# A change to a kernel

A Trainium2 kernel in Tile for eight cores. Each change is traced through the code before it is run; then its result is given, and at the end why.

## The inputs

From the reference program:

~~~python
kernel_name = 'mk_seq_preln_d2_jaxref_r8_d94889'
~~~

The reference program's inputs, by name, type and shape, before any split over the cores:

~~~text
L0_attn_x: bfloat16 [8, 256, 128]
L0_attn_Wq: bfloat16 [1024, 128]
L0_attn_Wk: bfloat16 [1024, 128]
L0_attn_Wv: bfloat16 [2048, 128]
L0_attn_Wb: bfloat16 [16, 128]
L0_attn_Wa: bfloat16 [16, 128]
L0_attn_A_log: bfloat16 [16]
L0_attn_dt_bias: bfloat16 [16]
L0_attn_Wo: bfloat16 [128, 2048]
L0_attn_conv_q: bfloat16 [1024, 4]
L0_attn_conv_k: bfloat16 [1024, 4]
L0_attn_conv_v: bfloat16 [2048, 4]
L0_ffn_weight: bfloat16 [128, 128]
L1_attn_wq: bfloat16 [128, 128]
L1_attn_wk: bfloat16 [32, 128]
L1_attn_wv: bfloat16 [32, 128]
L1_attn_wo: bfloat16 [128, 128]
L1_ffn_Wr: bfloat16 [8, 128]
L1_ffn_Wg: bfloat16 [8, 512, 128]
L1_ffn_Wu: bfloat16 [8, 512, 128]
L1_ffn_Wd: bfloat16 [8, 128, 512]
~~~

## The kernel

This version passes the check below.

~~~python
import ml_dtypes
import numpy as np
from concourse import mybir
from concourse.kernels.custom_comms.mesh import tile_mesh_allgather_device, tile_mesh_alltoall_device
import concourse.bass as bass
F32 = mybir.dt.float32
BF = mybir.dt.bfloat16
HF = mybir.dt.float16
ALU = mybir.AluOpType
ACTF = mybir.ActivationFunctionType
AX = mybir.AxisListType
ET = mybir.EngineType
ALL = [list(range(8))]
CORES = ("core_a", "core_b", "hbm")
NEG = -30000.0
def input_shard_spec():
    return {
        "L0_attn_x": (CORES, None, None),
        "L0_attn_Wq": (CORES, None),
        "L0_attn_Wk": (CORES, None),
        "L0_attn_Wv": (CORES, None),
        "L0_attn_Wb": (CORES, None),
        "L0_attn_Wa": (CORES, None),
        "L0_attn_A_log": (CORES,),
        "L0_attn_dt_bias": (CORES,),
        "L0_attn_Wo": (None, CORES),
        "L0_attn_conv_q": (CORES, None),
        "L0_attn_conv_k": (CORES, None),
        "L0_attn_conv_v": (CORES, None),
        "L1_ffn_Wg": (CORES, None, None),
        "L1_ffn_Wu": (CORES, None, None),
        "L1_ffn_Wd": (CORES, None, None),
    }
def _constants():
    p = np.arange(128)
    same = (p[:, None] // 64) == (p[None, :] // 64)
    t = p % 64
    c = {}
    ident = np.eye(128)
    ident64 = (t[:, None] == np.arange(64)[None, :]).astype(float)
    bt = (same & (t[:, None] <= t[None, :])).astype(float)
    bt2 = (same & (t[:, None] > t[None, :])).astype(float)
    ones64 = same.astype(float)
    m1 = (t[:, None] > np.arange(64)[None, :]).astype(float)
    m2 = (t[:, None] <= np.arange(64)[None, :]).astype(float)
    mneg = np.where(np.arange(64)[None, :] < t[:, None], NEG, 0.0)
    lv1 = np.where((t[:, None] % 2 == 1) & (np.arange(64)[None, :] == t[:, None] - 1), -1.0, 0.0)
    lv = []
    for m in (2, 4, 8, 16, 32):
        cols = np.arange(64)
        odd = cols[(cols // m) % 2 == 1]
        lv.append(((t[:, None] // m) == (odd[None, :] // m - 1)).astype(np.uint8))
    cu = np.repeat(np.concatenate(lv, 1), 2, axis=1)
    hones = np.stack([(p < 64), (p >= 64)], 1).astype(float)
    onesc = np.full((128, 1), 1.0 / 128)
    causq = np.where(p[None, :] > p[:, None], NEG, 0.0)
    kmask = np.stack([((p // 8) % 4 == m) for m in range(4)], 1).astype(float)
    gmask = np.stack([((p // 32) == g) for g in range(4)], 1).astype(float) * (8.0 ** -0.5)
    parts = [
        ("ident", ident), ("ident64", ident64), ("bt", bt), ("bt2", bt2), ("m1", m1), ("m2", m2),
        ("mneg", mneg), ("lv1", np.repeat(lv1, 2, axis=1)), ("identp", np.repeat(ident64, 2, axis=1)), ("hones", hones), ("onesc", onesc), ("causq", causq),
    ]
    off, arrs, o = {}, [], 0
    for n, a in parts:
        if a.shape[1] % 2:
            a = np.concatenate([a, np.zeros((128, 1))], 1)
        off[n] = (o, a.shape[1])
        o += a.shape[1]
        arrs.append(a)
    cb = np.concatenate(arrs, 1).astype(ml_dtypes.bfloat16)
    cf = np.concatenate([bt, ones64, kmask, gmask], 1).astype(np.float32)
    offf = {"bt": (0, 128), "ones64": (128, 128), "kmask": (256, 4), "gmask": (260, 4)}
    ch = np.concatenate([ident, ident64], 1).astype(np.float16)
    return cb, off, cf, offf, ch, cu
def bcm(ap, n):
    s = list(ap.shape)
    return ap.unsqueeze(len(s)).broadcast_to(s + [n])
def bci(ap, n):
    s = list(ap.shape)
    return ap.unsqueeze(1).broadcast_to([s[0], n] + s[1:])
def kernel(tc, ins, outs):
    nc = tc.nc
    V, S, G, T, SY = nc.vector, nc.scalar, nc.gpsimd, nc.tensor, nc.sync
    out = outs[0]
    cb_np, offb, cf_np, offf, ch_np, cu_np = _constants()
    NCB = offb["causq"][0]
    cb_d = nc.inline_tensor(cb_np, name="cbt")
    cf_d = nc.inline_tensor(cf_np, name="cft")
    cu_d = nc.inline_tensor(cu_np, name="cut")
    ch_d = nc.inline_tensor(ch_np, name="cht")
    with tc.sbuf_pool(name="sb", bufs=1) as sb, tc.tile_pool(name="wk", bufs=2) as wk:
        pcm = [tc.tile_pool(name="ps", bufs=4, space=bass.MemoryType.PSUM)]
        pool = [pcm[0].__enter__(), ("ps", 4), ("po", 4)]
        def ps(name="ps", dt=F32, k=1):
            tag, bufs = pool[k]
            return pool[0].tile([128, 512 if dt == F32 else 1024], dt, name=name, tag=tag, bufs=bufs)
        def psb(name="psb"):
            return ps(name, BF)
        def psh(name="psh"):
            return ps(name, HF)
        def po_(name="po"):
            return ps(name, F32, 2)
        share = {"P0": "XT", "P1": "WT", "YA": "VKQ1", "dst": "VKQ2", "qg": "kh0", "kx": "kh1", "T0": "VKQ3"}
        for g in range(4):
            share.update({
                          "dg%d" % g: "QD%d" % g, "T1_%d" % g: "KQT%d" % g, "rg%d" % g: "LL%d" % g, "hh%d" % g: "LM%d" % g, "ue%d" % g: "X%d" % g, "acc": "GL0", "egn": "x2p"})
        def t_(shape, dt, name):
            return sb.tile(shape, dt, name=name, tag=share.get(name, name))
        S.preload_act_table_set("natural_log_exp_and_others")
        x_sb = t_([128, 2, 128], BF, "x_sb")
        SY.dma_start(out=x_sb[:], in_=ins["L0_attn_x"][0].rearrange("(i p) d -> p i d", p=128))
        cw = t_([128, 4, 4], BF, "cw")
        S.dma_start(out=cw[:, 2:4, :], in_=ins["L0_attn_conv_v"].rearrange("(i p) d -> p i d", p=128))
        S.dma_start(out=cw[:, 1, :], in_=ins["L0_attn_conv_k"][:, :])
        S.dma_start(out=cw[:, 0, :], in_=ins["L0_attn_conv_q"][:, :])
        wn = t_([128, 4, 128], BF, "wn")
        S.dma_start(out=wn[:, 2:4, :], in_=ins["L0_attn_Wv"].rearrange("(i p) d -> p i d", p=128))
        ch = t_([128, 192], HF, "ch")
        SY.dma_start(out=ch[:], in_=ch_d[:, :])
        SY.dma_start(out=wn[:, 0, :], in_=ins["L0_attn_Wq"][:, :])
        S.dma_start(out=wn[:, 1, :], in_=ins["L0_attn_Wk"][:, :])
        cb = t_([128, cb_np.shape[1]], BF, "cb")
        S.dma_start(out=cb[:, 0:NCB], in_=cb_d[:, 0:NCB])
        lab = t_([4, 128], BF, "lab")
        SY.dma_start(out=lab[0:2, :], in_=ins["L0_attn_Wa"][:, :])
        SY.dma_start(out=lab[2:4, :], in_=ins["L0_attn_Wb"][:, :])
        cf = t_([128, cf_np.shape[1]], F32, "cf")
        SY.dma_start(out=cf[:], in_=cf_d[:, :])
        hc = t_([128, 2], BF, "hc")
        for h in range(2):
            SY.dma_start(out=hc[64 * h:64 * h + 64, 0:1], in_=ins["L0_attn_A_log"][h:h + 1].unsqueeze(0).broadcast_to([64, 1]))
            SY.dma_start(out=hc[64 * h:64 * h + 64, 1:2], in_=ins["L0_attn_dt_bias"][h:h + 1].unsqueeze(0).broadcast_to([64, 1]))
        identh = ch[:, 0:128]
        ident64h = ch[:, 128:192]
        def CB(n):
            o, w = offb[n]
            return cb[:, o:o + w]
        def CF(n):
            o, w = offf[n]
            return cf[:, o:o + w]
        ident = CB("ident")
        ident64 = CB("ident64")
        cu = t_([128, 320], mybir.dt.uint8, "cu")
        SY.dma_start(out=cu[:], in_=cu_d[:, :])
        SY.dma_start(out=cb[:, NCB:], in_=cb_d[:, NCB:])
        egn = t_([128, 2, 4, 128], BF, "egn")
        SY.dma_start(out=egn[:, 0], in_=ins["L1_ffn_Wg"][0].rearrange("(i p) d -> p i d", p=128))
        SY.dma_start(out=egn[:, 1], in_=ins["L1_ffn_Wu"][0].rearrange("(i p) d -> p i d", p=128))
        edn = t_([128, 512], BF, "edn")
        SY.dma_start(out=edn[:], in_=ins["L1_ffn_Wd"][0])
        won = t_([128, 256], BF, "won")
        SY.dma_start(out=won[:], in_=ins["L0_attn_Wo"][:, :])
        ffw = t_([128, 128], BF, "ffw")
        SY.dma_start(out=ffw[:], in_=ins["L0_ffn_weight"][:, :])
        aw = t_([128, 2, 128], BF, "aw")
        SY.dma_start(out=aw[:, 0, :], in_=ins["L1_attn_wq"][:, :])
        SY.dma_start(out=aw[:, 1, :], in_=ins["L1_attn_wo"][:, :])
        akv = t_([64, 128], BF, "akv")
        SY.dma_start(out=akv[0:32, :], in_=ins["L1_attn_wk"][:, :])
        SY.dma_start(out=akv[32:64, :], in_=ins["L1_attn_wv"][:, :])
        wr = t_([8, 128], BF, "wr")
        SY.dma_start(out=wr[:], in_=ins["L1_ffn_Wr"][:, :])
        lnlast, lnact = [None], [None]
        def layernorm(src, name, dt=HF):
            sl = src if isinstance(src, list) else [src[:, i, :] for i in range(2)]
            st = wk.tile([128, 2, 6], F32, name=name + "st")
            mv = wk.tile([128, 2, 2], F32, name=name + "mv")
            rs = wk.tile([128, 2], F32, name=name + "rs")
            xn = t_([128, 2, 128], dt, name + "xn")
            for i in range(2):
                V.bn_stats(out=st[:, i, :], in_=sl[i])
                V.bn_aggr(out=mv[:, i, :], in_=st[:, i, :])
            V.tensor_scalar(rs[:], mv[:, :, 1], 1e-5, None, ALU.add)
            S.activation(rs[:], rs[:], ACTF.Ln)
            lnact[0] = S.activation(rs[:], rs[:], ACTF.Exp, scale=-0.5)
            for i in range(2):
                lnlast[0] = V.tensor_scalar(xn[:, i, :], sl[i], mv[:, i, 0:1], rs[:, i:i + 1], ALU.subtract, ALU.mult)
            return xn
        trl = [None]
        def transp2(xn, name):
            pt = psh(name + "pt")
            xT = t_([128, 256], HF, name + "xT")
            for i in range(2):
                trl[0] = T.transpose(pt[:, 128 * i:128 * i + 128], xn[:, i, :], identh)
            V.tensor_copy(xT[:], pt[:, 0:256])
            return xT
        VKQ = [t_([128, 8, 256], HF, "VKQ%d" % g) for g in range(4)]
        def conv_pe(g, n2, hold):
            pv = (po_ if n2 % 2 else ps)("pv")
            hold.append(pv)
            for u in range(2):
                n = 8 * g + 2 * n2 + u
                b, c = n // 4, n % 4
                for j in range(4):
                    for h in range(2):
                        T.matmul(pv[64 * h:64 * h + 64, 256 * u:256 * u + 256], XT[:, b, 1 + j + 64 * c:65 + j + 64 * c],
                                 WT[:, j, h, :], start=(j == 0), stop=(j == 3))
        si = [None]
        def conv_act(g, n2, hold):
            si[0] = S.activation(VKQ[g][:, 2 * n2:2 * n2 + 2, :], hold[n2][:].rearrange("p (n c) -> p n c", n=2), ACTF.Silu)
        def conv(g):
            hold = []
            for n2 in range(4):
                conv_pe(g, n2, hold)
                with tc.issue_after(di.ins):
                    conv_act(g, n2, hold)
                if n2 == 3:
                    norm(g)
                yield
        DDs, QD, GD = [None] * 4, [None] * 4, [None] * 4
        def decaymats(g):
            gs = slice(8 * g, 8 * g + 8)
            lam = wk.tile([128, 2, 8, 64], HF, name="lam")
            V.tensor_tensor(lam[:, 0], bcm(lab16[:, 0, gs], 64), bci(CB("m1"), 8), ALU.mult)
            V.tensor_tensor(lam[:, 1], bcm(lab16[:, 0, gs], 64), bci(CB("m2"), 8), ALU.mult)
            DL = t_([128, 4, 64, 2], HF, "DL%d" % g)
            DM = t_([128, 8, 64], HF, "DM%d" % g)
            DDs[g] = (DL, DM)
            ii = None
            for k in range(2):
                pd = (po_ if k else ps)("pd")
                T.matmul(pd[:], CB("bt") if k == 0 else CB("bt2"), lam[:, k], start=True, stop=False)
                rhs = bcm(lab16[:, 1, gs], 64) if k == 0 else bci(CB("mneg"), 8)
                T.matmul(pd[:], ident, rhs, start=False, stop=True)
                if k == 0:
                    S.activation(DL[:].rearrange("p a s b -> p a b s"), pd[:].rearrange("p (a b s) -> p a b s", b=2, s=64), ACTF.Exp)
                else:
                    ii = S.activation(DM[:].rearrange("p n s -> p (n s)"), pd[:], ACTF.Exp)
            return ii
        def decaydiag(g):
            gs = slice(8 * g, 8 * g + 8)
            QD[g] = t_([128, 8, 64], HF, "QD%d" % g)
            G.tensor_tensor(QD[g][:], bcm(ex[:, 0, gs], 64), bci(ident64, 8), ALU.mult)
        XT = t_([128, 8, 260], HF, "XT")
        WT = t_([128, 4, 2, 256], HF, "WT")
        mine = t_([128, 260], HF, "mine")
        cwf = t_([128, 4, 4], F32, "cwf")
        wabT = t_([128, 2, 2], BF, "wabT")
        dgs = [t_([128, 4, 128], BF, "dg%d" % i) for i in range(4)]
        with tc.manual_schedule(engines={ET.PE, ET.DVE, ET.Activation}):
            G.memset(mine[:, 0:4], 0.0)
            xn = layernorm(x_sb, "l1")
            pt = psh("pt0")
            for i in range(2):
                trl[0] = T.transpose(pt[:, 128 * i:128 * i + 128], xn[:, i, :], identh)
            V.tensor_copy(mine[:, 4:260], pt[:, 0:256])
            V.tensor_copy(cwf[:], cw[:])
            for i in (2, 3, 1, 0):
                V.tensor_tensor(dgs[i][:], bcm(cwf[:, i, :], 128), bci(identh, 4), ALU.mult)
                pw = ps("pw")
                T.matmul(pw[:], wn[:, i, :], dgs[i][:].rearrange("p j o -> p (j o)"), start=True, stop=True)
                if i >= 2:
                    S.copy(WT[:, :, i - 2, 0:128], pw[:].rearrange("p (j o) -> p j o", j=4))
                else:
                    lo = 192 if i == 0 else 128
                    S.copy(WT[:, :, :, lo:lo + 64], pw[:].rearrange("p (j h o) -> p j h o", j=4, h=2))
            pt = psb("ptab")
            T.transpose(pt[:, 0:4], lab[:], ident[0:4, 0:4])
            V.tensor_copy(wabT[:].rearrange("p h k -> p k h"), pt[:, 0:4].rearrange("p (k h) -> p k h", k=2))
            tile_mesh_allgather_device(tc, XT[:], mine[:], "R p f -> S p R f", replica_groups=ALL)
            pab = ps("pab")
            for n in range(32):
                b, c = n // 4, n % 4
                for h in range(2):
                    T.matmul(pab[64 * h:64 * h + 64, 2 * n:2 * n + 2], XT[:, b, 4 + 64 * c:68 + 64 * c], wabT[:, h, :], start=True, stop=True)
            hcf = t_([128, 2], F32, "hcf")
            V.tensor_copy(hcf[:], hc[:])
            nA = t_([128, 1], F32, "nA")
            S.activation(nA[:], hcf[:, 0:1], ACTF.Exp)
            V.tensor_scalar(nA[:], nA[:], -1.0, None, ALU.mult)
            zz = t_([128, 2, 32], F32, "zz")
            pabv = pab[:, 0:64].rearrange("p (n k) -> p k n", k=2)
            V.tensor_scalar(zz[:, 0, :], pabv[:, 0, :], hcf[:, 1:2], None, ALU.add)
            V.tensor_scalar(zz[:, 1, :], pabv[:, 1, :], -1.0, None, ALU.mult)
            za = t_([128, 2, 32], F32, "za")
            V.scalar_tensor_tensor(za[:], zz[:], -1.0, zz[:], ALU.mult, ALU.min)
            S.activation(za[:], za[:], ACTF.Exp)
            S.activation(za[:], za[:], ACTF.Ln, bias=1.0)
            sp = t_([128, 2, 32], F32, "sp")
            V.scalar_tensor_tensor(sp[:], zz[:], 0.0, za[:], ALU.max, ALU.add)
            la = t_([128, 32], F32, "la")
            V.tensor_scalar(la[:], sp[:, 0, :], nA[:, 0:1], None, ALU.mult)
            lnb = t_([128, 32], F32, "lnb")
            V.tensor_scalar(lnb[:], sp[:, 1, :], -1.0, float(np.log(2.0)), ALU.mult, ALU.add)
            lab16 = t_([128, 2, 32], HF, "lab16")
            V.tensor_scalar(lab16[:, 0, :], la[:], -60000.0, None, ALU.max)
            V.tensor_scalar(lab16[:, 1, :], lnb[:], -60000.0, None, ALU.max)
            pg = ps("pg")
            gg = t_([128, 2, 32], F32, "gg")
            ex = t_([128, 4, 32], F32, "ex")
            hold = []
            conv_pe(0, 0, hold)
            conv_pe(0, 1, hold)
            T.matmul(pg[:, 0:32], CF("bt"), la[:], start=True, stop=True)
            T.matmul(pg[:, 32:64], CF("ones64"), la[:], start=True, stop=True)
            V.tensor_copy(gg[:].rearrange("p a n -> p (a n)"), pg[:, 0:64])
            V.tensor_copy(ex[:, 0, :], gg[:, 0, :])
            V.tensor_tensor(ex[:, 1, :], gg[:, 0, :], lnb[:], ALU.add)
            V.tensor_tensor(ex[:, 2, :], gg[:, 1, :], gg[:, 0, :], ALU.subtract)
            V.tensor_copy(ex[:, 3, :], gg[:, 1, :])
            S.activation(ex[:], ex[:], ACTF.Exp)
            decaydiag(0)
            decaydiag(1)
            conv_act(0, 0, hold)
            conv_act(0, 1, hold)
            for i in (2, 3):
                conv_pe(0, i, hold)
                conv_act(0, i, hold)
            hold = []
            for g in range(4):
                di = decaymats(g)
                conv_pe(1, g, hold)
            for g in range(4):
                conv_act(1, g, hold)
        woT = t_([128, 2, 128], BF, "woT")
        src = t_([128, 8, 2, 128], HF, "src")
        HS = [slice(0, 64), slice(64, 128)]
        I32 = mybir.dt.int32
        def rsqrt8(y, x, g):
            a = wk.tile([128, 8], F32, name="rsa")
            V.tensor_scalar(y.bitcast(I32), x.bitcast(I32), 1, None, ALU.logical_shift_right)
            V.tensor_scalar(y.bitcast(I32), y.bitcast(I32), -1.0, float(0x5F3759DF), ALU.mult, ALU.add)
            for _ in range(2):
                V.tensor_tensor(a[:], y, y, ALU.mult)
                V.scalar_tensor_tensor(a[:], a[:], -0.5, x, ALU.mult, ALU.mult)
                V.scalar_tensor_tensor(y, a[:], 1.5, y, ALU.add, ALU.mult)
        norms = [None] * 4
        lbi = [None]
        LBS = [t_([128, 4, 2, 64, 2], HF, "LB%d" % g) for g in range(4)]
        for g in range(4):
            G.memset(LBS[g][:], 0.0)
        def norm(g):
            gs = slice(8 * g, 8 * g + 8)
            vk = VKQ[g]
            sq = t_([128, 8, 64], BF, "sq%d" % g)
            V.tensor_tensor(sq[:], vk[:, :, 128:192], vk[:, :, 128:192], ALU.mult)
            ssk = t_([128, 8], F32, "ssk%d" % g)
            V.reduce_sum(out=ssk[:], in_=sq[:], axis=AX.X)
            rk = t_([128, 3, 8], F32, "rk%d" % g)
            V.tensor_scalar(ssk[:], ssk[:], 1e-12, None, ALU.max)
            rsqrt8(rk[:, 0, :], ssk[:], g)
            kh = t_([128, 8, 64], HF, "kh%d" % g)
            ksl = vk[:, :, 128:192]
            V.tensor_tensor(kh[:], ksl, bcm(rk[:, 0, :], 64), ALU.mult)
            V.scalar_tensor_tensor(rk[:, 1, :], rk[:, 0, :], -1.0, ex[:, 1, gs], ALU.mult, ALU.mult)
            V.tensor_tensor(rk[:, 2, :], rk[:, 0, :], ex[:, 2, gs], ALU.mult)
            norms[g] = (kh, rk)
        def qa_step(g, QAT):
            pq = po_("pqa")
            for u in range(8):
                for hs in HS:
                    mm(pq[hs, 64 * u:64 * u + 64], VKQ[g][hs, u, 192:256], QD[g][hs, u, :], start=True, stop=True)
            S.copy(QAT[:].rearrange("p n t -> p (n t)"), pq[:])
        lastmm = [None]
        def mm(*args, **kw):
            lastmm[0] = T.matmul(*args, **kw)
        def chain(g):
            gs = slice(8 * g, 8 * g + 8)
            vk = VKQ[g]
            DL, DM = DDs[g]
            kh, rk = norms[g]
            ksl = vk[:, :, 128:192]
            yield
            KQT = t_([128, 8, 2, 64], HF, "KQT%d" % g)
            pt = psh("ptk")
            for u in range(8):
                for hs in HS:
                    T.transpose(pt[hs, 128 * u + 64:128 * u + 128], vk[hs, u, 192:256], ident64h[hs, :])
            for u in range(8):
                for hs in HS:
                    T.transpose(pt[hs, 128 * u:128 * u + 64], kh[hs, u, :], ident64h[hs, :])
            V.tensor_copy(KQT[:].rearrange("p n k t -> p (n k t)"), pt[:])
            yield
            LM = t_([128, 8, 64], HF, "LM%d" % g)
            GL = t_([128, 4, 64, 2], HF, "GL%d" % g)
            GM = t_([128, 8, 64], HF, "GM%d" % g)
            QAT = t_([128, 8, 64], HF, "QAT%d" % g)
            for q in range(2):
                pk = (po_ if q else ps)("pk")
                for u in range(4):
                    for hs in HS:
                        mm(pk[hs, 128 * u:128 * u + 128], KQT[hs, 4 * q + u, 0, :], KQT[hs, 4 * q + u, :, :], start=True, stop=True)
                pkv = pk[:].rearrange("p (a b k t) -> p k a b t", a=2, b=2, k=2)
                S.copy(GL[:, 2 * q:2 * q + 2].rearrange("p a t b -> p a b t"), pkv[:, 0])
                S.copy(GM[:, 4 * q:4 * q + 4].rearrange("p (a b) t -> p a b t", b=2), pkv[:, 1])
            LL = t_([128, 4, 64, 2], HF, "LL%d" % g)
            V.tensor_tensor(LL[:], GL[:], DL[:], ALU.mult)
            LB = LBS[g]
            for h in range(2):
                lbi[0] = G.tensor_copy(LB[HS[h], :, h].rearrange("p a t b -> p a (t b)"), LL[HS[h]].rearrange("p a t b -> p a (t b)"))
            qa_step(g, QAT)
            yield
            Z = t_([128, 4, 64, 2], HF, "Z%d" % g)
            X = t_([128, 4, 64, 2], HF, "X%d" % g)
            def fl(t):
                return t[:].rearrange("p a t b -> p a (t b)")
            def f32(t):
                return t[:].rearrange("p a t b -> p (a t b)").bitcast(F32)
            V.tensor_tensor(fl(X), fl(LL), bci(CB("lv1"), 4), ALU.mult)
            V.tensor_tensor(fl(X), fl(X), bci(CB("identp"), 4), ALU.add)
            V.transpose(f32(Z), f32(X))
            yield
            for lev, m in enumerate((2, 4, 8, 16, 32)):
                zq = Z[:].rearrange("p a (q two m) b -> p a q two (m b)", two=2, m=m)[:, :, :, 1, :]
                zodd = Z[:].rearrange("p a (q two m) b -> p b a q two m", two=2, m=m)[:, :, :, :, 1, :]
                pV = po_("pV")
                for u in range(8):
                    if m == 2:
                        for hs in HS:
                            mm(pV[hs, 32 * u:32 * u + 32], LL[hs, u // 2, :, u % 2], zodd[hs, u % 2, u // 2], start=True, stop=True)
                    else:
                        mm(pV[:, 32 * u:32 * u + 32], LB[:, u // 2, :, :, u % 2], zodd[:, u % 2, u // 2], start=True, stop=True)
                Vs = wk.tile([128, 8, 32], HF, name="Vs%d" % g)
                S.mul(Vs[:].rearrange("p n j -> p (n j)"), pV[:, 0:256], -1.0)
                yield
                pZ = ps("pZ")
                pZv = pZ[:, 0:256].rearrange("p (a j b) -> p a j b", a=4, b=2)
                for u in range(8):
                    for hs in HS:
                        mm(pZv[hs, u // 2, :, u % 2], X[hs, u // 2, :, u % 2], Vs[hs, u, :], start=True, stop=True)
                V.copy_predicated(zq, bci(cu[:, 64 * lev:64 * lev + 64].rearrange("p (q x) -> p q x", x=2 * m), 4), pZ[:, 0:256].rearrange("p (a q x) -> p a q x", a=4, x=2 * m))
                if m < 32:
                    V.transpose(f32(X), f32(Z))
                yield
            kb = t_([128, 8, 64], HF, "kb%d" % g)
            kd = t_([128, 8, 64], HF, "kd%d" % g)
            G.tensor_tensor(kb[:], ksl, bcm(rk[:, 1, :], 64), ALU.mult)
            G.tensor_tensor(kd[:], ksl, bcm(rk[:, 2, :], 64), ALU.mult)
            qsq = t_([128, 8, 64], BF, "qsq%d" % g)
            with tc.issue_after(lbi[0].ins):
                G.tensor_tensor(LM[:], GM[:], DM[:], ALU.mult)
                G.tensor_tensor(qsq[:], KQT[:, :, 1, :], KQT[:, :, 1, :], ALU.mult)
            yield
            WK = t_([128, 8, 64], HF, "WK%d" % g)
            pW = ps("pW")
            for u in range(8):
                for hs in HS:
                    mm(pW[hs, 64 * u:64 * u + 64], kb[hs, u, :], Z[hs, u // 2, :, u % 2], start=True, stop=True)
            S.copy(WK[:].rearrange("p n t -> p (n t)"), pW[:])
            yield
            SS = None
            OT = osq = None
            pend, stage = [], []
            def out_a():
                if not pend:
                    return
                hf, OT, osq = pend.pop(0)
                pR = ps("pR")
                for bb in range(2):
                    for h in range(2):
                        mm(pR[:, 2 * bb + h:2 * bb + h + 1], osq[:, h, bb, :], CB("onesc")[:, 0:1], start=True, stop=True)
                    mm(pR[:, 4 + 2 * bb:6 + 2 * bb], qsq[:, 4 * bb + 2 * hf:4 * bb + 2 * hf + 2, :], CB("hones"), start=True, stop=True)
                rr = wk.tile([128, 2, 4], F32, name="rr%d" % g)
                V.tensor_scalar(rr[:, 1, :], pR[:, 4:8], 1e-12, 1e-6, ALU.max, ALU.mult)
                V.tensor_tensor(rr[:, 0, :], rr[:, 1, :], pR[:, 0:4], ALU.add)
                S.activation(rr[:, 0, :], rr[:, 0, :], ACTF.Ln)
                S.activation(rr[:, 0, :], rr[:, 0, :], ACTF.Exp, scale=-0.5)
                stage.append((hf, OT, rr))
            def out_b():
                if not stage:
                    return
                hf, OT, rr = stage.pop(0)
                pP = ps("pP")
                for bb in range(2):
                    for h in range(2):
                        mm(pP[:, 256 * bb + 128 * h:256 * bb + 128 * h + 128], OT[:, h, bb, :], woT[:, h, :], start=True, stop=True)
                for bb in range(2):
                    tmp = wk.tile([128, 128], F32, name="ptmp%d" % g)
                    S.mul(tmp[:], pP[:, 256 * bb:256 * bb + 128], rr[:, 0, 2 * bb:2 * bb + 1])
                    V.scalar_tensor_tensor(src[:, 2 * g + bb, hf, :], pP[:, 256 * bb + 128:256 * bb + 256], rr[:, 0, 2 * bb + 1:2 * bb + 2], tmp[:], ALU.mult, ALU.add)
            for c in range(4):
                if 0 < c < 3:
                    SA = wk.tile([128, 2, 128], F32, name="SA%d" % g, bufs=1)
                    G.tensor_tensor(SA[:], SS[:], bcm(ex[:, 3, gs].rearrange("p (b c) -> p b c", c=4)[:, :, c], 128), ALU.mult)
                U = wk.tile([128, 2, 128], HF, name="U%d" % g)
                pU = ps("pU")
                for bb in range(2):
                    for hs in HS:
                        mm(pU[hs, 128 * bb:128 * bb + 128], Z[hs, 2 * bb + c // 2, :, c % 2], vk[hs, 4 * bb + c, 0:128], start=True, stop=(c == 0))
                    if c > 0:
                        for hs in HS:
                            mm(pU[hs, 128 * bb:128 * bb + 128], WK[hs, 4 * bb + c, :], SS[hs, bb, :], start=False, stop=True)
                V.tensor_copy(U[:].rearrange("p b d -> p (b d)"), pU[:, 0:256])
                yield
                S2 = None
                if c < 3:
                    S2 = wk.tile([128, 2, 128], HF, name="S2%d" % g)
                    pS = ps("pS")
                    for bb in range(2):
                        for hs in HS:
                            mm(pS[hs, 128 * bb:128 * bb + 128], kd[hs, 4 * bb + c, :], U[hs, bb, :], start=True, stop=True)
                    if c == 0:
                        S.copy(S2[:].rearrange("p b d -> p (b d)"), pS[:, 0:256])
                    else:
                        V.tensor_tensor(S2[:].rearrange("p b d -> p (b d)"), pS[:, 0:256], SA[:].rearrange("p b d -> p (b d)"), ALU.add)
                yield
                if c % 2 == 0:
                    pO = [po_("pO0"), po_("pO1")]
                    OT = wk.tile([128, 2, 2, 128], HF, name="OT%d" % g)
                    osq = wk.tile([128, 2, 2, 128], BF, name="osq%d" % g)
                for h in range(2):
                    hs = HS[h]
                    for bb in range(2):
                        o = 128 * bb + 64 * (c % 2)
                        mm(pO[h][:, o:o + 64], U[hs, bb, :], LM[hs, 4 * bb + c, :], start=True, stop=(c == 0))
                        if c > 0:
                            mm(pO[h][:, o:o + 64], SS[hs, bb, :], QAT[hs, 4 * bb + c, :], start=False, stop=True)
                SS = S2
                if c % 2 == 1:
                    hf = c // 2
                    for h in range(2):
                        V.tensor_copy(OT[:, h].rearrange("p b t -> p (b t)"), pO[h][:, 0:256])
                        S.activation(osq[:, h].rearrange("p b t -> p (b t)"), pO[h][:, 0:256], ACTF.Square)
                    pend.append((hf, OT, osq))
                if c >= 2:
                    yield
                    out_a()
                    if c == 3:
                        yield
                        out_b()
                        yield
                        out_a()
                        yield
                        out_b()
                yield
        def extra():
            pt = psb("ptwo")
            for h in range(2):
                T.transpose(pt[:, 128 * h:128 * h + 128], won[:, 128 * h:128 * h + 128], ident)
            V.tensor_copy(woT[:].rearrange("p h d -> p (h d)"), pt[:, 0:256])
            yield
            for k in range(2):
                pt = psb("pte")
                for i in range(4):
                    T.transpose(pt[:, 128 * i:128 * i + 128], egn[:, k, i, :], ident)
                V.tensor_copy(emine[:, 512 * k:512 * k + 512], pt[:, 0:512])
                yield
            pt = psb("pte")
            for i in range(4):
                T.transpose(pt[:, 128 * i:128 * i + 128], edn[:, 128 * i:128 * i + 128], ident)
            V.tensor_copy(emine[:, 1024:1536], pt[:, 0:512])
        emine = t_([128, 1536], BF, "emine")
        EW = t_([128, 8, 1536], BF, "EW")
        norm(0)
        norm(1)
        decaydiag(2)
        decaydiag(3)
        late = [conv(2), conv(3)]
        ex_ = extra()
        acts = {"2": late[0], "3": late[1], "x": ex_}
        for i, k in enumerate("abcd"):
            acts[k] = chain(i)
        with tc.manual_schedule(engines={ET.PE}):
            for k in "":
                next(acts[k], None)
        for k in "2222a3333abxabcxabcdxabcdxabcdabcdt":
            if k == "t":
                with tc.issue_after(si[0].ins):
                    S.preload_act_table_set("natural_log_exp_and_others")
            else:
                next(acts[k], None)
        live = [acts[k] for k in "abcd"]
        while live:
            live = [c for c in live if next(c, c) is None]
        tile_mesh_allgather_device(tc, EW[:], emine[:], "R p f -> S p R f", replica_groups=ALL)
        dst = t_([128, 8, 256], HF, "dst")
        tile_mesh_alltoall_device(tc, dst[:], src[:].rearrange("p b i d -> p b (i d)"), replica_groups=ALL)
        pcm[0].__exit__(None, None, None)
        pcm[0] = tc.tile_pool(name="ps2", bufs=8, space=bass.MemoryType.PSUM)
        pool[:] = [pcm[0].__enter__(), ("ps", 6), ("po", 2)]
        sgn = t_([128, 128], BF, "sgn")
        S.sign(sgn[:], ffw[:])
        pt = psb("ptf")
        T.transpose(pt[:, 0:128], sgn[:], ident)
        sgT = t_([128, 128], HF, "sgT")
        S.copy(sgT[:], pt[:, 0:128])
        awT = t_([128, 2, 128], BF, "awT")
        pt = psb("pta")
        for i in range(2):
            T.transpose(pt[:, 128 * i:128 * i + 128], aw[:, i, :], ident)
        T.transpose(pt[:, 256:320], akv[:], ident[0:64, 0:64])
        T.transpose(pt[:, 320:328], wr[:], ident[0:8, 0:8])
        S.copy(awT[:].rearrange("p i d -> p (i d)"), pt[:, 0:256])
        kvT = t_([128, 64], HF, "kvT")
        S.copy(kvT[:], pt[:, 256:320])
        wrT = t_([128, 8], BF, "wrT")
        S.copy(wrT[:], pt[:, 320:328])
        wkrep = t_([128, 4, 4, 8], BF, "wkrep")
        G.tensor_copy(wkrep[:], kvT[:, 0:32].rearrange("p (g d) -> p g d", g=4).unsqueeze(2).broadcast_to([128, 4, 4, 8]))
        def warm(n, after):
            dm = ps("dm")
            with tc.issue_after(after.ins):
                for k in range(n):
                    T.matmul(dm[:, 0:128], ident, ident, start=True, stop=True)
        pxs = []
        for i in range(2):
            px = ps("px")
            T.matmul(px[:, 0:128], ident, x_sb[:, i, :], start=True, stop=False)
            for r in range(8):
                T.matmul(px[:, 0:128], ident, dst[:, r, 128 * i:128 * i + 128], start=False, stop=(r == 7))
            pxs.append(px)
        x1 = t_([128, 2, 128], F32, "x1")
        for i in range(2):
            S.copy(x1[:, i, :], pxs[i][:, 0:128])
        xT2 = transp2(layernorm([p[:, 0:128] for p in pxs], "l2"), "l2")
        pf = ps("pf")
        for i in range(2):
            pe = T.matmul(pf[:, 128 * i:128 * i + 128], xT2[:, 128 * i:128 * i + 128], sgT[:], start=True, stop=True)
        x2 = t_([128, 2, 128], F32, "x2")
        warm(22, pe)
        V.tensor_tensor(x2[:].rearrange("p i d -> p (i d)"), pf[:, 0:256], x1[:].rearrange("p i d -> p (i d)"), ALU.add)
        xT3 = transp2(layernorm(x2, "l3"), "l3")
        warm(4, trl[0])
        pq = ps("pq")
        pkk = ps("pkk")
        T.matmul(pq[:, 0:256], awT[:, 0, :], xT3[:], start=True, stop=True)
        T.matmul(pkk[:, 0:256], wkrep[:].rearrange("p g m d -> p (g m d)"), xT3[:], start=True, stop=True)
        pvv = ps("pvv")
        for i in range(2):
            T.matmul(pvv[:, 32 * i:32 * i + 32], xT3[:, 128 * i:128 * i + 128], kvT[:, 32:64], start=True, stop=True)
        qg = t_([128, 4, 256], HF, "qg")
        kx = t_([128, 4, 256], HF, "kx")
        S.mul(qg[:, 0, :], pq[:, 0:256], CF("gmask")[:, 0:1])
        for g in range(4):
            if g == 3:
                k3 = S.mul(kx[:, g, :], pkk[:, 0:256], CF("kmask")[:, g:g + 1])
            else:
                V.tensor_scalar(kx[:, g, :], pkk[:, 0:256], CF("kmask")[:, g:g + 1], None, ALU.mult)
        for g in range(1, 4):
            with tc.issue_after(k3.ins):
                S.mul(qg[:, g, :], pq[:, 0:256], CF("gmask")[:, g:g + 1])
        va = t_([128, 2, 4, 9], HF, "va")
        G.memset(va[:], 1.0)
        V.tensor_copy(va[:, :, :, 0:8], pvv[:, 0:64].rearrange("p (i g d) -> p i g d", i=2, g=4))
        nm = t_([128, 4, 12], F32, "nm")
        P0 = t_([128, 16, 128], HF, "P0")
        P1 = t_([128, 16, 256], HF, "P1")
        T0 = t_([128, 16, 128], HF, "T0")
        T1 = [t_([128, 4, 2, 128], HF, "T1_%d" % g) for g in range(4)]
        def scores(g):
            p0 = ps("sc")
            T.matmul(p0[:], ident, bci(CB("causq"), 4), start=True, stop=False)
            T.matmul(p0[:], qg[:, g, 0:128], kx[:, :, 0:128], start=False, stop=True)
            V.tensor_reduce(out=nm[:, g, 0:4], in_=p0[:].rearrange("p (m k) -> p m k", m=4), axis=AX.X, op=ALU.max, negate=True)
            for m in range(4):
                h = 4 * g + m
                S.activation(P0[:, h, :], p0[:, 128 * m:128 * m + 128], ACTF.Exp, bias=nm[:, g, m:m + 1])
            for m2 in range(2):
                p1 = ps("sc")
                T.matmul(p1[:], qg[:, g, 128:256], kx[:, 2 * m2:2 * m2 + 2, :], start=True, stop=False)
                T.matmul(p1[:].rearrange("p (m k) -> p m k", m=2)[:, :, 128:256], ident, bci(CB("causq"), 2), start=False, stop=True)
                V.tensor_reduce(out=nm[:, g, 4 + 2 * m2:6 + 2 * m2], in_=p1[:].rearrange("p (m k) -> p m k", m=2), axis=AX.X, op=ALU.max, negate=True)
                for u in range(2):
                    h = 4 * g + 2 * m2 + u
                    S.activation(P1[:, h, :], p1[:, 256 * u:256 * u + 256], ACTF.Exp, bias=nm[:, g, 4 + 2 * m2 + u:5 + 2 * m2 + u])
        def flips(g):
            pt = ps("ptp", HF, 2)
            for m in range(4):
                T.transpose(pt[:, 128 * m:128 * m + 128], P0[:, 4 * g + m, :], identh)
            V.tensor_copy(T0[:, 4 * g:4 * g + 4].rearrange("p h q -> p (h q)"), pt[:, 0:512])
            pt = ps("ptp", HF, 2)
            for m in range(4):
                for k in range(2):
                    T.transpose(pt[:, 256 * m + 128 * k:256 * m + 128 * k + 128], P1[:, 4 * g + m, 128 * k:128 * k + 128], identh)
            t1 = T1[g][:].rearrange("p h k q -> p (h k q)")
            if g == 3:
                S.copy(t1[:, 512:1024], pt[:, 512:1024])
                V.tensor_copy(t1[:, 0:512], pt[:, 0:512])
            else:
                V.tensor_copy(t1, pt[:])
        scores(0)
        for g in range(4):
            if g < 3:
                scores(g + 1)
            flips(g)
        rd = t_([128, 2, 16], F32, "rd")
        ctx = t_([128, 2, 128], HF, "ctx")
        for i in range(2):
            pc = ps("pc")
            for h in range(16):
                g = h // 4
                if i == 0:
                    T.matmul(pc[:, 9 * h:9 * h + 9], T0[:, h, :], va[:, 0, g, :], start=True, stop=True)
                else:
                    for k in range(2):
                        T.matmul(pc[:, 9 * h:9 * h + 9], T1[g][:, h % 4, k, :], va[:, k, g, :], start=(k == 0), stop=(k == 1))
            pcv = pc[:, 0:144].rearrange("p (h e) -> p h e", e=9)
            V.reciprocal(rd[:, i, :], pcv[:, :, 8])
            V.tensor_tensor(ctx[:, i, :].rearrange("p (h d) -> p h d", d=8), pcv[:, :, 0:8], bcm(rd[:, i, :], 8), ALU.mult)
        cT = transp2(ctx, "ctx")
        po = ps("po")
        for i in range(2):
            pe = T.matmul(po[:, 128 * i:128 * i + 128], cT[:, 128 * i:128 * i + 128], awT[:, 1, :], start=True, stop=True)
        x3 = t_([128, 2, 128], F32, "x3")
        warm(10, pe)
        V.tensor_tensor(x3[:].rearrange("p i d -> p (i d)"), po[:, 0:256], x2[:].rearrange("p i d -> p (i d)"), ALU.add)
        x3h = t_([128, 2, 128], HF, "x3h")
        G.tensor_copy(x3h[:], x3[:])
        x4n = layernorm(x3, "l4")
        x3T = t_([128, 256], HF, "x3T")
        pt = ps("x3pt", HF, 2)
        for i in range(2):
            tp = T.transpose(pt[:, 128 * i:128 * i + 128], x3h[:, i, :], identh)
        with tc.issue_after(lnact[0].ins):
            S.copy(x3T[:], pt[:, 0:256])
        warm(10, tp)
        xT4 = transp2(x4n, "l4")
        warm(5, trl[0])
        px3 = ps("px3", F32, 2)
        for i in range(2):
            T.matmul(px3[:, 128 * i:128 * i + 128], x3T[:].rearrange("p (t i) -> p i t", i=2)[:, i, :], identh, start=True, stop=True)
        acc = t_([128, 2, 128], F32, "acc")
        S.copy(acc[:].rearrange("p i d -> p (i d)"), px3[:, 0:256])
        x4i = xT4[:].rearrange("p (t i) -> p i t", i=2)
        pl = ps("pl")
        for i in range(2):
            T.matmul(pl[:, 8 * i:8 * i + 8], x4i[:, i, :], wrT[:], start=True, stop=True)
        lg = t_([128, 2, 8], F32, "lg")
        V.tensor_copy(lg[:].rearrange("p i e -> p (i e)"), pl[:, 0:16])
        mx = t_([128, 2, 8], F32, "mx")
        eg = t_([128, 2, 8], F32, "eg")
        mk = t_([128, 2, 8], F32, "mk")
        st = t_([128, 2, 4], F32, "moest")
        cmb = t_([128, 2, 8], F32, "cmb")
        def router():
            for i in range(2):
                V.max(out=mx[:, i, :], in_=lg[:, i, :])
                V.tensor_scalar(eg[:, i, :], lg[:, i, :], mx[:, i, 0:1], None, ALU.subtract)
                S.activation(eg[:, i, :], eg[:, i, :], ACTF.Exp, accum_out=st[:, i, 0:1])
                V.tensor_scalar(mk[:, i, :], lg[:, i, :], mx[:, i, 1:2], None, ALU.is_ge)
                V.tensor_tensor(mk[:, i, :], mk[:, i, :], eg[:, i, :], ALU.mult)
                V.reduce_sum(out=st[:, i, 1:2], in_=mk[:, i, :], axis=AX.X)
                V.scalar_tensor_tensor(st[:, i, 2:3], st[:, i, 0:1], float(np.finfo(np.float32).eps), st[:, i, 1:2], ALU.mult, ALU.add)
                V.reciprocal(st[:, i, 3:4], st[:, i, 2:3])
                V.tensor_scalar(cmb[:, i, :], mk[:, i, :], st[:, i, 3:4], None, ALU.mult)
        router()
        rgs = [t_([128, 512], BF, "rg%d" % k) for k in range(4)]
        hhs_ = [t_([128, 512], BF, "hh%d" % k) for k in range(4)]
        ues = [t_([128, 512], BF, "ue%d" % k) for k in range(4)]
        y = t_([128, 2, 128], BF, "y")
        for e in range(8):
            hhs = []
            for f2 in range(2):
                pgm = ps("pgm")
                for u in range(2):
                    fo = 256 * f2 + 128 * u
                    T.matmul(pgm[:, 256 * u:256 * u + 256], EW[:, e, fo:fo + 128], xT4[:], start=True, stop=True)
                rg = rgs[(2 * e + f2) % 4]
                S.activation(rg[:], pgm[:], ACTF.Relu)
                pum = ps("pum")
                for u in range(2):
                    fo = 256 * f2 + 128 * u
                    T.matmul(pum[:, 256 * u:256 * u + 256], EW[:, e, 512 + fo:512 + fo + 128], xT4[:], start=True, stop=True)
                hh = hhs_[(2 * e + f2) % 4]
                if f2 == 0:
                    V.tensor_tensor(hh[:], pum[:], rg[:], ALU.mult)
                else:
                    ue = ues[e % 4]
                    S.copy(ue[:], pum[:])
                    (G if 1 <= e <= 6 else V).tensor_tensor(hh[:], ue[:], rg[:], ALU.mult)
                hhs.append(hh)
            pa = po_("pacc")
            for i in range(2):
                for f2 in range(2):
                    for u in range(2):
                        fo = 1024 + 256 * f2 + 128 * u
                        T.matmul(pa[:, 128 * i:128 * i + 128], hhs[f2][:, 256 * u:256 * u + 256].rearrange("p (t i) -> p i t", i=2)[:, i, :], EW[:, e, fo:fo + 128],
                                 start=(f2 == 0 and u == 0), stop=(f2 == 1 and u == 1))
            for i in range(2):
                V.scalar_tensor_tensor(y[:, i, :] if e == 7 else acc[:, i, :], pa[:, 128 * i:128 * i + 128], cmb[:, i, e:e + 1], acc[:, i, :], ALU.mult, ALU.add)
        YA = t_([128, 8, 256], BF, "YA")
        tile_mesh_allgather_device(tc, YA[:], y[:].rearrange("p i d -> p (i d)"), "R p f -> S p R f", replica_groups=ALL)
        SY.dma_start(out=out[:, :, :].rearrange("b (p i) d -> p b (i d)", i=2), in_=YA[:])
        pcm[0].__exit__(None, None, None)
~~~

## The check

Each version is built for the chip and then run in the instruction-level simulator with its race detector on. The run must end, and the outputs must be finite and agree with the reference within bounds. A version can fail by a data race, a semaphore race, a deadlock, NaN or inf, wrong values, a read of memory that it has not written, or a refusal by the build. The simulator fills memory that was never written with NaN and refuses most reads of bytes that still belong to an earlier tile. Tile gives a tile its slot at its first write; tiles of one tag take their slots in the order in which the code first writes them, while other ready work may be reordered; a deadlock over slots is found when the kernel is built.

## Change 1, to the kernel above

~~~diff
--- before.py
+++ after.py
@@ -160,6 +160,8 @@
         SY.dma_start(out=akv[32:64, :], in_=ins["L1_attn_wv"][:, :])
         wr = t_([8, 128], BF, "wr")
         SY.dma_start(out=wr[:], in_=ins["L1_ffn_Wr"][:, :])
+        epsc = t_([128, 1], F32, "epsc")
+        V.memset(epsc[:], 1e-5)
         lnlast, lnact = [None], [None]
         def layernorm(src, name, dt=HF):
             sl = src if isinstance(src, list) else [src[:, i, :] for i in range(2)]
@@ -170,8 +172,7 @@
             for i in range(2):
                 V.bn_stats(out=st[:, i, :], in_=sl[i])
                 V.bn_aggr(out=mv[:, i, :], in_=st[:, i, :])
-            V.tensor_scalar(rs[:], mv[:, :, 1], 1e-5, None, ALU.add)
-            S.activation(rs[:], rs[:], ACTF.Ln)
+            S.activation(rs[:], mv[:, :, 1], ACTF.Ln, bias=epsc[:, 0:1])
             lnact[0] = S.activation(rs[:], rs[:], ACTF.Exp, scale=-0.5)
             for i in range(2):
                 lnlast[0] = V.tensor_scalar(xn[:, i, :], sl[i], mv[:, i, 0:1], rs[:, i:i + 1], ALU.subtract, ALU.mult)
@@ -613,19 +614,19 @@
         warm(4, trl[0])
         pq = ps("pq")
         pkk = ps("pkk")
+        T.matmul(pkk[:, 0:256], wkrep[:].rearrange("p g m d -> p (g m d)"), xT3[:], start=True, stop=True)
         T.matmul(pq[:, 0:256], awT[:, 0, :], xT3[:], start=True, stop=True)
-        T.matmul(pkk[:, 0:256], wkrep[:].rearrange("p g m d -> p (g m d)"), xT3[:], start=True, stop=True)
         pvv = ps("pvv")
         for i in range(2):
             T.matmul(pvv[:, 32 * i:32 * i + 32], xT3[:, 128 * i:128 * i + 128], kvT[:, 32:64], start=True, stop=True)
         qg = t_([128, 4, 256], HF, "qg")
         kx = t_([128, 4, 256], HF, "kx")
-        S.mul(qg[:, 0, :], pq[:, 0:256], CF("gmask")[:, 0:1])
         for g in range(4):
-            if g == 3:
-                k3 = S.mul(kx[:, g, :], pkk[:, 0:256], CF("kmask")[:, g:g + 1])
+            if g >= 2:
+                S.mul(kx[:, g, :], pkk[:, 0:256], CF("kmask")[:, g:g + 1])
             else:
                 V.tensor_scalar(kx[:, g, :], pkk[:, 0:256], CF("kmask")[:, g:g + 1], None, ALU.mult)
+        k3 = S.mul(qg[:, 0, :], pq[:, 0:256], CF("gmask")[:, 0:1])
         for g in range(1, 4):
             with tc.issue_after(k3.ins):
                 S.mul(qg[:, g, :], pq[:, 0:256], CF("gmask")[:, g:g + 1])
@@ -738,6 +739,16 @@
         hhs_ = [t_([128, 512], BF, "hh%d" % k) for k in range(4)]
         ues = [t_([128, 512], BF, "ue%d" % k) for k in range(4)]
         y = t_([128, 2, 128], BF, "y")
+        def down(e, hhs):
+            pa = po_("pacc")
+            for i in range(2):
+                for f2 in range(2):
+                    for u in range(2):
+                        fo = 1024 + 256 * f2 + 128 * u
+                        T.matmul(pa[:, 128 * i:128 * i + 128], hhs[f2][:, 256 * u:256 * u + 256].rearrange("p (t i) -> p i t", i=2)[:, i, :], EW[:, e, fo:fo + 128],
+                                 start=(f2 == 0 and u == 0), stop=(f2 == 1 and u == 1))
+            for i in range(2):
+                V.scalar_tensor_tensor(y[:, i, :] if e == 7 else acc[:, i, :], pa[:, 128 * i:128 * i + 128], cmb[:, i, e:e + 1], acc[:, i, :], ALU.mult, ALU.add)
         for e in range(8):
             hhs = []
             for f2 in range(2):
@@ -752,22 +763,17 @@
                     fo = 256 * f2 + 128 * u
                     T.matmul(pum[:, 256 * u:256 * u + 256], EW[:, e, 512 + fo:512 + fo + 128], xT4[:], start=True, stop=True)
                 hh = hhs_[(2 * e + f2) % 4]
-                if f2 == 0:
+                if f2 == 0 or e == 7:
                     V.tensor_tensor(hh[:], pum[:], rg[:], ALU.mult)
                 else:
                     ue = ues[e % 4]
                     S.copy(ue[:], pum[:])
                     (G if 1 <= e <= 6 else V).tensor_tensor(hh[:], ue[:], rg[:], ALU.mult)
                 hhs.append(hh)
-            pa = po_("pacc")
-            for i in range(2):
-                for f2 in range(2):
-                    for u in range(2):
-                        fo = 1024 + 256 * f2 + 128 * u
-                        T.matmul(pa[:, 128 * i:128 * i + 128], hhs[f2][:, 256 * u:256 * u + 256].rearrange("p (t i) -> p i t", i=2)[:, i, :], EW[:, e, fo:fo + 128],
-                                 start=(f2 == 0 and u == 0), stop=(f2 == 1 and u == 1))
-            for i in range(2):
-                V.scalar_tensor_tensor(y[:, i, :] if e == 7 else acc[:, i, :], pa[:, 128 * i:128 * i + 128], cmb[:, i, e:e + 1], acc[:, i, :], ALU.mult, ALU.add)
+            if e:
+                down(e - 1, prev)
+            prev = hhs
+        down(7, prev)
         YA = t_([128, 8, 256], BF, "YA")
         tile_mesh_allgather_device(tc, YA[:], y[:].rearrange("p i d -> p (i d)"), "R p f -> S p R f", replica_groups=ALL)
         SY.dma_start(out=out[:, :, :].rearrange("b (p i) d -> p b (i d)", i=2), in_=YA[:])
~~~

### Trace

1. Hunks in order.
 - (a) New SBUF tile `epsc`, [128, 1] F32, filled by `V.memset(epsc[:], 1e-5)`.
 - (b) `layernorm` drops the DVE add into `rs`; the Ln ACTIVATE reads `mv[:, :, 1]` with `bias=epsc[:, 0:1]`.
 - (c) The `pkk` matmul now precedes the `pq` matmul (tag `ps`).
 - (d) `kx` slices 2 and 3 go to ScalarE, slices 0 and 1 stay on DVE; the `qg` slice 0 multiply moves after the `kx` loop and becomes `k3`.
 - (e) New helper `down(e, hhs)` holds the `pacc` matmuls and the accumulation.
 - (f) For e == 7, f2 == 1, DVE multiplies `pum` by `rg` directly, with no `ue`.
 - (g) `down(e - 1, prev)` runs one expert late, and `down(7, prev)` after the loop.

2. Hunk (a). The name `epsc` is not a key of `share`, so its tag is its own and no earlier tile holds its slot. A row is 4 bytes, 32 after padding. The memset covers all 128 partitions and its only column. It stands before the first `layernorm` call in the code, so the Ln's read has a traced writer.

3. Could `manual_schedule(engines={ET.PE, ET.DVE, ET.Activation})` strand the memset? It lies outside and before that block and has no inputs, so it is ready at once. The first Ln on Activation waits for it and for `bn_aggr`. Nothing the memset needs comes from inside the block, so no cycle can be formed.

4. Hunk (b), operands. The input `mv[:, :, 1]` is [128, 2] with a step of two fp32 elements, and the output `rs[:]` is [128, 2]. The Trainium skill's ScalarE page gives ACTIVATE as func(scale * in + bias), with the bias allowed as a [128,1] per-partition pointer. With scale 1 this is Ln(var + 1e-5), the old value. `nm[:, g, m:m + 1]` already uses the same form of bias.

5. Does `rs` lose its first writer? The removed add was its writer; the Ln now writes both columns before `Exp` reads them in place. The later DVE reads `rs[:, i:i + 1]` follow `Exp`. `mv` gains a ScalarE reader, and its slot is released only after all accessors, that one included. The wait from DVE to ScalarE on `rs` leaves with the add; the Ln's dependency on `mv` replaces it.

6. Hunk (c). `pq = ps("pq")` and `pkk = ps("pkk")` are called in the old order, but `pkk` is written first. The slot comes at the first write, so `pkk` takes the earlier of the six. Can slots run out? Live around here are `pkk`, `pq`, `pvv`, and perhaps the `l3pt` transpose and a `dm` warm tile, which end without needing `pq` or `pkk`. That is at most five of six, and the swapped pair have no dependency on each other. `wkrep` and `awT` are both written far above.

7. Hunk (d), values by g. g=0 and g=1 are DVE into `kx[:, 0]` and `kx[:, 1]`; g=2 and g=3 are `S.mul` with `CF("kmask")[:, g:g + 1]`, the operand form the old g=3 used. All four slices are written once. `qg` slice 0 comes from `k3`, slices 1 to 3 from the loop. No slice is left unwritten before `scores(0)` reads `qg[:, 0]` and all of `kx`.

8. ScalarE and DVE both read the bank of `pkk`. Would that be a PSUM collision? The Trainium skill's PSUM page makes even read against read an error on one bank and quadrant. Tile serialises two engines on one bank of a tile, and no critical section is opened here, so the DVE reads and the ScalarE reads are kept apart. `pq` is a separate tile and so a separate bank.

9. `issue_after(k3.ins)` adds edges on ScalarE from `k3` to `qg` 1 to 3. `k3` depends on the `pq` matmul only, and that matmul depends on none of these. No cycle. `k3` is bound before the loop that uses it.

10. Hunk (e). The body matches the removed lines; `e` and `hhs` are parameters, while `po_`, `EW`, `cmb`, `acc` and `y` are bound. Each `i` opens one group of four matmuls on its own 128 columns: start at f2=0, u=0, stop at f2=1, u=1. Group i=0 finishes before group i=1 starts, so the second start's clearing of bits does no harm to a finished sum.

11. Hunk (g), `hh` rotation by hand, index (2e + f2) % 4.
 - e=0 writes 0 and 1; no `down`; `prev` is bound.
 - e=1 writes 2 and 3, then `down(0)` reads 0 and 1.
 - e=2 writes 0 and 1: `down(0)` already stands earlier in the code, so a WAR dependency orders the overwrite. Then `down(1)` reads 2 and 3.
 - e=5 writes 2 and 3 after `down(3)`, then `down(4)` reads 0 and 1.
 - e=7 writes 2 and 3 after `down(5)`, then `down(6)` reads 0 and 1; last, `down(7)` reads 2 and 3.
 Four buffers are exactly enough for a lag of one.

12. Could the lag deadlock? `hh` of expert e+1 waits for `down(e-1)`, which needs only `hh` of e-1 and a `po` slot. With two `po` slots, `pacc` of e-1 waits for the accumulation of e-3. That accumulation needs `cmb` and `acc`, both written earlier. `pgm` and `pum` are drained by ScalarE and DVE without any `pacc`. Every wait points backward in code order.

13. The accumulation runs e = 0 to 7 in the same order; e=7 writes both halves of `y` before the gather. `YA` follows `down(7, prev)`, so the gather reads finished data.

14. Hunk (f). At e=7, f2=1, `V.tensor_tensor(hh[:], pum[:], rg[:], ALU.mult)` has one PSUM input and one SBUF input, within the one-PSUM-input limit, and it is the f2=0 form. `ues[3]` is still written at e=3 and read there, so it is no orphan. Skipping the bf16 rounding of `ue` changes values only at rounding size.

15. Weighing. No fault has been found. The riskiest new access is the e+1 overwrite of `hh` against the delayed `down(e - 1)`; it closes because `down(e - 1, prev)` is traced before the next expert's writes to that pair. The ScalarE and DVE reads of `pkk` come next and are serialised. The version is expected to pass.

Verdict before the run: it passes the check (chance of passing: 94 in 100).

### Result

The version passed the check.

## Why change 1 passed

A near version read memory that it had not written, or went out of bounds:

~~~text
concourse.bass_interp.WorkerFailure: Worker process crashed during simulation: 1 (exit code 1), 2 (exit code 1), 3 (exit code 1), 4 (exit code 1), 5 (exit code 1), 6 (exit code 1), 7 (exit code 1), 8 (exit code 1)
Worker 1 raised RuntimeError: Attempt to read data for sbuf tensor kx_2607 (id: 258) accessed memory that's partially uninitialized
(The other workers' errors are in this exception's `raised`, and on stderr.)
~~~

From that version to this one:

~~~diff
--- before.py
+++ after.py
@@ -622,11 +622,10 @@
         qg = t_([128, 4, 256], HF, "qg")
         kx = t_([128, 4, 256], HF, "kx")
-        for g in (2, 0, 1, 3):
-            if g == 3:
-                k3 = S.mul(qg[:, 0, :], pq[:, 0:256], CF("gmask")[:, 0:1])
-            elif g == 2:
+        for g in range(4):
+            if g >= 2:
                 S.mul(kx[:, g, :], pkk[:, 0:256], CF("kmask")[:, g:g + 1])
             else:
                 V.tensor_scalar(kx[:, g, :], pkk[:, 0:256], CF("kmask")[:, g:g + 1], None, ALU.mult)
+        k3 = S.mul(qg[:, 0, :], pq[:, 0:256], CF("gmask")[:, 0:1])
         for g in range(1, 4):
             with tc.issue_after(k3.ins):
~~~

The place most open to a break was the redistribution of the four `kx` slices. Here `for g in range(4)` sends g = 0 and 1 to `V.tensor_scalar(kx[:, g, :], ...)` and g = 2 and 3 to `S.mul(kx[:, g, :], ...)`, so every slice has one writer, and `k3 = S.mul(qg[:, 0, :], ...)` stands outside the loop.

The near version looped over `(2, 0, 1, 3)` and spent g = 3 on the `qg` multiply. Only `kx` slices 2, 0 and 1 were written. `scores` reads `kx[:, :, 0:128]` and, at m2 = 1, `kx[:, 2:4, :]`, both of which take in slice 3. The message names `kx_2607` as "partially uninitialized", which fits one missing slice of four. The differing lines contain no other loss of a `kx` write.

The rule is the checker's: a matmul's read of never-written memory is refused. `kx` shares the tag `kh1` with `kh` of chain 1, which is 1,024 bytes per partition against 2,048 for `kx`; slice 3 takes bytes 1,536 to 2,047, so that earlier tile never wrote them either.

The delayed `down` is also sound: four `hh` buffers serve a lag of one expert, and `down(e - 1, prev)` is traced before the next expert rewrites that pair.

On a chip. No chip run of this version is shown, and a pass in the simulator leaves that open.

The trace in hindsight. The forecast was right. Step 7 decided it: it counted all four `kx` slices as written before `scores(0)`, exactly what the near version lacked. Step 11 closes the `hh` rotation; recounted, experts 0 to 7 alternate pairs 0, 1 and 2, 3 correctly. Step 14's one-PSUM-input count holds. Step 9 is false: "`k3` depends on the `pq` matmul only"; `k3` also reads `cf` through `CF("gmask")` and writes `qg`, whose tag `kh0` was `kh` of chain 0. Neither depends on `qg` slices 1 to 3, so its no-cycle result stands. Step 12 is false where it says that `pgm` and `pum` are drained "without any `pacc`": at f2=0 (and at e=7, f2=1) the drain of `pum` writes `hh`, which from e=2 on must wait for the `pacc` matmuls of expert e-2 that read that buffer, and the drain of `pgm` into a reused `rg` waits behind such `hh` writes. Its `down(e-1)` also needs `EW`, not only `hh` and a `po` slot. All these waits point backward in code order, so its no-deadlock result stands. The pass settles the doubts about slots in steps 6 and 12 for the build and simulator.

To carry over. When a loop that fills a tile slice by slice is split between engines or has one trip given to another job, list which slice each trip writes and compare the list with the full range the later matmuls read.
